# A change to a kernel

A Trainium2 kernel in raw Bass. Each change is traced through the code before it is run; then its result is given, and at the end why.

## The inputs

The reference program's inputs, by name, type and shape:

~~~text
dense_ctx: float32 [1024, 16]
ids: int32 [1024, 32]
tbl_0: float32 [1000, 64]
tbl_1: float32 [125000, 64]
tbl_2: float32 [1000, 64]
tbl_3: float32 [1250, 64]
tbl_4: float32 [1000, 64]
tbl_5: float32 [125000, 64]
tbl_6: float32 [1250, 64]
tbl_7: float32 [1000, 64]
tbl_8: float32 [1250, 64]
tbl_9: float32 [1000, 64]
tbl_10: float32 [12500, 64]
tbl_11: float32 [1000, 64]
tbl_12: float32 [12500, 64]
tbl_13: float32 [1250, 64]
tbl_14: float32 [1250, 64]
tbl_15: float32 [1250, 64]
tbl_16: float32 [12500, 64]
tbl_17: float32 [125000, 64]
tbl_18: float32 [1000, 64]
tbl_19: float32 [1250, 64]
tbl_20: float32 [1000, 64]
tbl_21: float32 [12500, 64]
tbl_22: float32 [1000, 64]
tbl_23: float32 [1000, 64]
tbl_24: float32 [12500, 64]
tbl_25: float32 [1000, 64]
tbl_26: float32 [12500, 64]
tbl_27: float32 [1000, 64]
tbl_28: float32 [1250, 64]
tbl_29: float32 [12500, 64]
tbl_30: float32 [1000, 64]
tbl_31: float32 [1000, 64]
W_top1: float32 [512, 512]
b_top1: float32 [512]
W_top2: float32 [512, 256]
b_top2: float32 [256]
W_top3: float32 [256, 1]
L0_rec_kernel: float32 [64, 496, 64]
~~~

## The kernel

This version passes the check below.

~~~python
import concourse.bass as bass
from concourse import mybir
from contextlib import ExitStack
BATCH, FIELDS, EMBED, CTX = 1024, 32, 64, 16
H1, H2 = 512, 256
P = 128
BT = BATCH // P
HALVES = 2
HB = BATCH // HALVES
FIRST = [0] * (FIELDS + 1)
for _c in range(1, FIELDS):
    FIRST[_c + 1] = FIRST[_c] + (_c + 1) // 2
TILES = FIRST[FIELDS]
BANK_TILES = P // 2
BANKS = TILES // BANK_TILES
GROUP = 4
FIELD_OF = [c for c in range(1, FIELDS) for _ in range((c + 1) // 2)]
SPARE = [c for c in range(1, FIELDS, 2)]
CHUNK = 8
CHUNKS = TILES // CHUNK
K_SLOTS, RAW_SLOTS = 4, 2
ROW_SLOTS = 3
MOV_SLOTS = 2
PSUM_SLOTS = 2
PROD_SLOTS = 8
PAIR_AHEAD, SPLIT_AHEAD = 7, 5
GATHER_BOUND = 12
def pair_at(c):
    if c <= GATHER_BOUND:
        return FIRST[c] - 1
    return max(FIRST[c] - PAIR_AHEAD, FIRST[c - 1] + 1) - 1
def split_at(c):
    if c <= GATHER_BOUND:
        return FIRST[c] - 1
    return max(FIRST[c] - SPLIT_AHEAD, FIRST[c - 1] + 1) - 1
def lo_at(c):
    return min(split_at(c) + 1, FIRST[c] - 1)
def chunk_at(k):
    return -1 if k < K_SLOTS else CHUNK * (k - K_SLOTS + 1) + 1
def pairs_until(c):
    return c // 2 + 1
def build(nc, ids, tables, kmat, ctx_t, w1, b1, w2, b2, w3, out):
    f32, f32r, i32 = mybir.dt.float32, mybir.dt.float32r, mybir.dt.int32
    ALU, ACT = mybir.AluOpType, mybir.ActivationFunctionType
    ctx = ExitStack()
    with ctx:
        def sb(name, shape, dt=f32):
            return ctx.enter_context(nc.sbuf_tensor(name, shape, dt))
        def sem(name):
            return ctx.enter_context(nc.semaphore(name))
        idx = sb("idx", [P, BT * FIELDS], i32)
        rows = sb("rows", [P, ROW_SLOTS, BT, 2, EMBED])
        twice = sb("twice", [P, MOV_SLOTS, BT, 2, EMBED])
        k_raw = sb("k_raw", [P, RAW_SLOTS, CHUNK * P])
        k_split = sb("k_split", [P, K_SLOTS, CHUNK * P], f32r)
        mov_hi = sb("mov_hi", [P, MOV_SLOTS, BATCH], f32r)
        mov_lo = sb("mov_lo", [P, MOV_SLOTS, BATCH], f32r)
        pairs = sb("pairs", [P, FIELDS // 2, BATCH])
        prod = sb("prod", [P, PROD_SLOTS, BATCH])
        z = sb("z", [P, BANKS, BATCH])
        ctx_rows = sb("ctx_rows", [P, BANKS, BATCH])
        ident = sb("ident", [P, P])
        pick = sb("pick", [P, 62])
        w1_sb = sb("w1_sb", [P, BANKS, H1])
        w2_sb = sb("w2_sb", [P, H1 // P, H2])
        w3_sb = sb("w3_sb", [P, H2 // P])
        b1_sb = sb("b1_sb", [P, H1 // P])
        b2_sb = sb("b2_sb", [P, H2 // P])
        y_sb = sb("y_sb", [1, BATCH])
        h1 = prod[:, 0:4, :]
        h2 = prod[:, 4:6, :]
        psum = ctx.enter_context(nc.psum_tensor("psum", [P, 8, HB], f32))
        tile_ps = [psum[:, 2 * s:2 * s + 2, :] for s in range(PSUM_SLOTS)]
        turn_ps = psum[:, 4:6, :].rearrange("p h b -> p (h b)")
        z_ps = psum[:, 6:8, :]
        idx_loaded = sem("idx_loaded")
        rows_loaded = [sem(f"rows_loaded{s}") for s in range(2 * ROW_SLOTS)]
        raw_loaded = [sem(f"raw_loaded{s}") for s in range(RAW_SLOTS)]
        weights_loaded = sem("weights_loaded")
        ctx_zeroed = sem("ctx_zeroed")
        ctx_loaded = sem("ctx_loaded")
        ident_blank = sem("ident_blank")
        pick_blank = sem("pick_blank")
        consts_set = sem("consts_set")
        k_hi_done = sem("k_hi_done")
        k_lo_done = sem("k_lo_done")
        doubled = sem("doubled")
        pair_turned = sem("pair_turned")
        field_turned = sem("field_turned")
        pair_done = sem("pair_done")
        mov_hi_done = sem("mov_hi_done")
        mov_lo_done = sem("mov_lo_done")
        tile_done = sem("tile_done")
        prod_done = sem("prod_done")
        summed = sem("summed")
        z_done = sem("z_done")
        h1_ps_done = sem("h1_ps_done")
        h1_done = sem("h1_done")
        h2_ps_done = sem("h2_ps_done")
        h2_done = sem("h2_done")
        y_ps_done = sem("y_ps_done")
        y_done = sem("y_done")
        stored = sem("stored")
        block = ctx.enter_context(nc.Block())
        @block.sync
        def _(sp):
            sp.dma_start(idx[:, :], ids).then_inc(idx_loaded, 16)
            for k in range(CHUNKS):
                if k >= RAW_SLOTS:
                    sp.wait_ge(k_lo_done, k - RAW_SLOTS + 1)
                for half in range(2):
                    sp.dma_start(k_raw[64 * half:64 * half + 64, k % RAW_SLOTS, :],
                                 kmat[:, k * CHUNK * P:(k + 1) * CHUNK * P]).then_inc(raw_loaded[k % RAW_SLOTS], 16)
                if k == 3:
                    for dst, src in ((w1_sb[:, :, :], w1.rearrange("(k p) f -> p k f", p=P)),
                                     (w2_sb[:, :, :], w2.rearrange("(k p) f -> p k f", p=P)),
                                     (w3_sb[:, :], w3), (b1_sb[:, :], b1), (b2_sb[:, :], b2)):
                        sp.dma_start(dst, src).then_inc(weights_loaded, 16)
                    sp.wait_ge(ctx_zeroed, 1)
                    for n, c in enumerate(SPARE):
                        tile = FIRST[c + 1] - 1
                        row = 32 * (tile % GROUP) + 2 * (tile % BANK_TILES // GROUP) + 1
                        sp.dma_start(ctx_rows[row:row + 1, tile // BANK_TILES, :],
                                     ctx_t[n:n + 1, :]).then_inc(ctx_loaded, 16)
            sp.wait_ge(y_done, HALVES)
            sp.dma_start(out.rearrange("b one -> one b"), y_sb[:, :]).then_inc(stored, 16)
            sp.wait_ge(stored, 16)
        @block.gpsimd
        def _(pool):
            nc.gpsimd.memset(ident[:, :], 0.0).then_inc(ident_blank, 1)
            pool.wait_ge(ident_blank, 1)
            nc.gpsimd.affine_select(out=ident[:, :], in_=ident[:, :], compare_op=ALU.not_equal, fill=1.0, base=0,
                                    pattern=[[-1, P]], channel_multiplier=1).then_inc(consts_set, 1)
            pool.wait_ge(idx_loaded, 16)
            for f in range(FIELDS):
                if f >= 2 * ROW_SLOTS:
                    before = f - 2 * ROW_SLOTS
                    pool.wait_ge(pair_turned, pairs_until(before))
                    if before:
                        pool.wait_ge(doubled, before)
                for t in range(BT):
                    nc.gpsimd.indirect_dma_start(
                        out=rows[:, f // 2 % ROW_SLOTS, t, f % 2, :], out_offset=None, in_=tables[f],
                        in_offset=bass.IndirectOffsetOnAxis(ap=idx[:, f * BT + t:f * BT + t + 1], axis=0),
                    ).then_inc(rows_loaded[f % (2 * ROW_SLOTS)], 16)
        @block.tensor
        def _(pe):
            def transpose_pair(c):
                for f in (c - 1, c):
                    pe.wait_ge(rows_loaded[f % (2 * ROW_SLOTS)], 16 * BT * (f // (2 * ROW_SLOTS) + 1))
                if c > 1:
                    pe.wait_ge(mov_lo_done, c - 1)
                for t in range(BT):
                    two_fields = rows[:, c // 2 % ROW_SLOTS, t, :, :].rearrange("p f j -> p (f j)")
                    last = nc.tensor.transpose(turn_ps[:, t * P:(t + 1) * P], two_fields, ident[:, :])
                last.then_inc(pair_turned, 1)
            def transpose_field(c):
                pe.wait_ge(doubled, c)
                if c % 2:
                    pe.wait_ge(pair_done, pairs_until(c))
                else:
                    pe.wait_ge(mov_lo_done, c - 1)
                for t in range(BT):
                    same_field = twice[:, c % MOV_SLOTS, t, :, :].rearrange("p f j -> p (f j)")
                    last = nc.tensor.transpose(turn_ps[:, t * P:(t + 1) * P], same_field, ident[:, :])
                last.then_inc(field_turned, 1)
            def prepare(after):
                for c in range(1, FIELDS):
                    if c % 2 and pair_at(c) == after:
                        transpose_pair(c)
                    if split_at(c) == after:
                        transpose_field(c)
            def sum_group(group, half):
                bank_first = group % (BANK_TILES // GROUP) == 0
                if bank_first:
                    pe.wait_ge(z_done, HALVES * (group // (BANK_TILES // GROUP)))
                t = group % (BANK_TILES // GROUP)
                pe.wait_ge(prod_done, GROUP * (group + 1))
                for g in range(GROUP):
                    last = nc.tensor.matmul(z_ps[32 * g:32 * g + 32, half, :], pick[:, 30 - 2 * t:62 - 2 * t],
                                            prod[:, (GROUP * group + g) % PROD_SLOTS, half * HB:(half + 1) * HB],
                                            start=bank_first, stop=t == BANK_TILES // GROUP - 1)
                last.then_inc(summed, 1)
            pe.wait_ge(consts_set, 3)
            prepare(-1)
            for n in range(TILES):
                c = FIELD_OF[n]
                if n == FIRST[c]:
                    pe.wait_ge(mov_lo_done, c)
                if n % CHUNK == 0:
                    pe.wait_ge(k_lo_done, n // CHUNK + 1)
                if n >= PSUM_SLOTS:
                    pe.wait_ge(prod_done, n - PSUM_SLOTS + 1)
                k_tile = k_split[:, n // CHUNK % K_SLOTS, n % CHUNK * P:(n % CHUNK + 1) * P]
                for half in range(HALVES):
                    b = slice(half * HB, (half + 1) * HB)
                    nc.tensor.matmul(tile_ps[n % PSUM_SLOTS][:, half, :], k_tile, mov_hi[:, c % MOV_SLOTS, b],
                                     start=True, stop=False)
                    last = nc.tensor.matmul(tile_ps[n % PSUM_SLOTS][:, half, :], k_tile, mov_lo[:, c % MOV_SLOTS, b],
                                            start=False, stop=True)
                last.then_inc(tile_done, 1)
                if n % GROUP in (1, 3) and n >= GROUP:
                    sum_group(n // GROUP - 1, n % GROUP // 2)
                prepare(n)
            for half in range(HALVES):
                sum_group(TILES // GROUP - 1, half)
            pe.wait_ge(weights_loaded, 5 * 16)
            pe.wait_ge(z_done, HALVES * BANKS)
            pe.wait_ge(prod_done, TILES)
            for half in range(HALVES):
                b = slice(half * HB, (half + 1) * HB)
                for m in range(H1 // P):
                    for k in range(BANKS):
                        last = nc.tensor.matmul(psum[:, 4 * half + m, :], w1_sb[:, k, m * P:(m + 1) * P], z[:, k, b],
                                                start=k == 0, stop=k == BANKS - 1)
                    last.then_inc(h1_ps_done, 1)
            for half in range(HALVES):
                b = slice(half * HB, (half + 1) * HB)
                pe.wait_ge(h1_done, H1 // P * (half + 1))
                for m in range(H2 // P):
                    for k in range(H1 // P):
                        last = nc.tensor.matmul(psum[:, 4 * half + m, :], w2_sb[:, k, m * P:(m + 1) * P], h1[:, k, b],
                                                start=k == 0, stop=k == H1 // P - 1)
                    last.then_inc(h2_ps_done, 1)
            for half in range(HALVES):
                b = slice(half * HB, (half + 1) * HB)
                pe.wait_ge(h2_done, H2 // P * (half + 1))
                for k in range(H2 // P):
                    last = nc.tensor.matmul(psum[0:1, 4 * half + 2, :], w3_sb[:, k:k + 1], h2[:, k, b],
                                            start=k == 0, stop=k == H2 // P - 1)
                last.then_inc(y_ps_done, 1)
        @block.scalar
        def _(act):
            def round_chunk(k):
                act.wait_ge(raw_loaded[k % RAW_SLOTS], 32 * (k // RAW_SLOTS + 1))
                if k >= K_SLOTS:
                    act.wait_ge(tile_done, CHUNK * (k - K_SLOTS + 1))
                nc.scalar.copy(k_split[:, k % K_SLOTS, :], k_raw[:, k % RAW_SLOTS, :]).then_inc(k_hi_done, 1)
            def double_field(c):
                act.wait_ge(rows_loaded[c % (2 * ROW_SLOTS)], 16 * BT * (c // (2 * ROW_SLOTS) + 1))
                if c > MOV_SLOTS:
                    act.wait_ge(field_turned, c - MOV_SLOTS)
                field = rows[:, c // 2 % ROW_SLOTS, :, c % 2, :]
                nc.scalar.copy(twice[:, c % MOV_SLOTS, :, :, :],
                               field.unsqueeze(2).broadcast_to([P, BT, 2, EMBED])).then_inc(doubled, 1)
            def keep_pair(c):
                act.wait_ge(pair_turned, pairs_until(c))
                nc.scalar.copy(pairs[:, c // 2, :], turn_ps).then_inc(pair_done, 1)
            def round_field(c):
                act.wait_ge(field_turned, c)
                if c > MOV_SLOTS:
                    act.wait_ge(tile_done, FIRST[c - MOV_SLOTS + 1])
                nc.scalar.copy(mov_hi[:, c % MOV_SLOTS, :], turn_ps).then_inc(mov_hi_done, 1)
            for n in range(-1, TILES):
                for k in range(CHUNKS):
                    if chunk_at(k) - 2 == n or (n == -1 and chunk_at(k) == -1):
                        round_chunk(k)
                for c in range(1, FIELDS):
                    if pair_at(c) == n:
                        double_field(c)
                    if c % 2 and pair_at(c) == n:
                        keep_pair(c)
                    if split_at(c) == n:
                        round_field(c)
            for half in range(HALVES):
                b = slice(half * HB, (half + 1) * HB)
                for m in range(H1 // P):
                    act.wait_ge(h1_ps_done, H1 // P * half + m + 1)
                    nc.scalar.activation(h1[:, m, b], psum[:, 4 * half + m, :], ACT.Relu,
                                         bias=b1_sb[:, m:m + 1]).then_inc(h1_done, 1)
            for half in range(HALVES):
                b = slice(half * HB, (half + 1) * HB)
                for m in range(H2 // P):
                    act.wait_ge(h2_ps_done, H2 // P * half + m + 1)
                    nc.scalar.activation(h2[:, m, b], psum[:, 4 * half + m, :], ACT.Relu,
                                         bias=b2_sb[:, m:m + 1]).then_inc(h2_done, 1)
            for half in range(HALVES):
                act.wait_ge(y_ps_done, half + 1)
                nc.scalar.copy(y_sb[:, half * HB:(half + 1) * HB], psum[0:1, 4 * half + 2, :]).then_inc(y_done, 1)
        @block.vector
        def _(dve):
            def finish_chunk(k):
                dve.wait_ge(k_hi_done, k + 1)
                lo = k_split[64:128, k % K_SLOTS, :]
                nc.vector.tensor_tensor(lo, k_raw[64:128, k % RAW_SLOTS, :], lo.bitcast(f32),
                                        ALU.subtract).then_inc(k_lo_done, 1)
            def finish_field(c):
                dve.wait_ge(mov_hi_done, c)
                nc.vector.tensor_tensor(mov_lo[:, c % MOV_SLOTS, :], turn_ps, mov_hi[:, c % MOV_SLOTS, :].bitcast(f32),
                                        ALU.subtract).then_inc(mov_lo_done, 1)
            def read_bank(bank):
                groups = HALVES * BANK_TILES // GROUP * (bank + 1)
                for half in range(HALVES):
                    b = slice(half * HB, (half + 1) * HB)
                    dve.wait_ge(summed, groups - 1 + half)
                    nc.vector.tensor_tensor(z[:, bank, b], z_ps[:, half, :], ctx_rows[:, bank, b],
                                            ALU.add).then_inc(z_done, 1)
            nc.vector.memset(pick[:, :], 0.0).then_inc(pick_blank, 1)
            dve.wait_ge(pick_blank, 1)
            nc.vector.memset(pick[0:64, 30:31], 1.0).then_inc(consts_set, 1)
            nc.vector.memset(pick[64:128, 31:32], 1.0).then_inc(consts_set, 1)
            nc.vector.memset(ctx_rows[:, :, :], 0.0).then_inc(ctx_zeroed, 1)
            for n in range(-1, TILES):
                if n >= 0:
                    c = FIELD_OF[n]
                    k = n - FIRST[c]
                    dve.wait_ge(tile_done, n + 1)
                    if n == FIRST[c] and c % 2:
                        dve.wait_ge(pair_done, pairs_until(c))
                    if n >= PROD_SLOTS:
                        dve.wait_ge(summed, HALVES * ((n - PROD_SLOTS) // GROUP + 1))
                    nc.vector.tensor_tensor(prod[:, n % PROD_SLOTS, :],
                                            tile_ps[n % PSUM_SLOTS].rearrange("p h b -> p (h b)"), pairs[:, k, :],
                                            ALU.mult).then_inc(prod_done, 1)
                for k in range(CHUNKS):
                    if chunk_at(k) == n:
                        finish_chunk(k)
                for c in range(1, FIELDS):
                    if lo_at(c) == n:
                        finish_field(c)
                if n % BANK_TILES == GROUP - 1 and n > GROUP:
                    if n < 2 * BANK_TILES:
                        dve.wait_ge(ctx_loaded, 16 * len(SPARE))
                    read_bank(n // BANK_TILES - 1)
            read_bank(BANKS - 1)
def kernel(ids, dense_ctx, W_top1, b_top1, W_top2, b_top2, W_top3, L0_rec_kernel, **tables):
    import numpy as np
    import concourse.bacc as bacc
    from concourse.bass_utils import run_bass_kernel_spmd
    slots, spare = [], []
    for c in range(1, FIELDS):
        for r in range(c + c % 2):
            if r < c:
                slots.append(r * FIELDS - r * (r + 1) // 2 + c - r - 1)
            else:
                spare.append(len(slots))
                slots.append(-1)
    kept = np.array([s for s, p in enumerate(slots) if p >= 0])
    pair = np.array([p for p in slots if p >= 0])
    K = np.asarray(L0_rec_kernel)
    kmat = np.zeros((EMBED, len(slots), EMBED), K.dtype)
    kmat[:, kept] = K[:, pair]
    tile = np.arange(len(slots)) // 2
    place = P * (tile // BANK_TILES) + 32 * (tile % GROUP) + 2 * (tile % BANK_TILES // GROUP) + np.arange(len(slots)) % 2
    W1 = np.asarray(W_top1)
    w1 = np.zeros_like(W1)
    w1[place[kept]] = W1[pair]
    w1[place[np.array(spare)]] = W1[len(pair):]
    arrays = {
        "ids": np.ascontiguousarray(np.asarray(ids).reshape(BT, P, FIELDS).transpose(1, 2, 0).reshape(P, FIELDS * BT)),
        "kmat": kmat.reshape(EMBED, -1),
        "ctx_t": np.ascontiguousarray(np.asarray(dense_ctx).T),
        "w1": w1,
        "b1": np.ascontiguousarray(np.asarray(b_top1).reshape(-1, P).T),
        "w2": np.ascontiguousarray(np.asarray(W_top2)),
        "b2": np.ascontiguousarray(np.asarray(b_top2).reshape(-1, P).T),
        "w3": np.ascontiguousarray(np.asarray(W_top3).reshape(-1, P).T),
    }
    for f in range(FIELDS):
        arrays[f"tbl_{f}"] = np.ascontiguousarray(np.asarray(tables[f"tbl_{f}"]))
    nc = bacc.Bacc("TRN2", target_bir_lowering=False, num_devices=1)
    ap = {name: nc.dram_tensor(f"{name}_dram", a.shape, mybir.dt.from_np(a.dtype), kind="ExternalInput").ap()
          for name, a in arrays.items()}
    out = nc.dram_tensor("y_dram", (BATCH, 1), mybir.dt.float32, kind="ExternalOutput").ap()
    build(nc, ap["ids"], [ap[f"tbl_{f}"] for f in range(FIELDS)], ap["kmat"], ap["ctx_t"],
          ap["w1"], ap["b1"], ap["w2"], ap["b2"], ap["w3"], out)
    result = run_bass_kernel_spmd(nc, [{f"{name}_dram": a for name, a in arrays.items()}], core_ids=[0])
    return result.results[0]["y_dram"]
~~~

## The check

Each version is built for the chip and then run in the instruction-level simulator with its race detector on. The run must end, and the outputs must be finite and agree with the reference within bounds. A version can fail by a data race, a semaphore race, a deadlock, NaN or inf, wrong values, a read of memory that it has not written, or a refusal by the build. The simulator fills memory that was never written with NaN and refuses most reads of bytes that still belong to an earlier tile.

## Change 1, to the kernel above

~~~diff
--- before.py
+++ after.py
@@ -14,31 +14,85 @@
 BANK_TILES = P // 2
 BANKS = TILES // BANK_TILES
 GROUP = 4
-FIELD_OF = [c for c in range(1, FIELDS) for _ in range((c + 1) // 2)]
+BANK_GROUPS = BANK_TILES // 4
+GROUP = 4
+GROUPS = TILES // GROUP
 SPARE = [c for c in range(1, FIELDS, 2)]
+HT = BT // HALVES
+C0 = 20
 CHUNK = 8
 CHUNKS = TILES // CHUNK
-K_SLOTS, RAW_SLOTS = 4, 2
+K_SLOTS = -(-FIRST[C0] // CHUNK)
+RAW_SLOTS = 2
 ROW_SLOTS = 3
 MOV_SLOTS = 2
-PSUM_SLOTS = 2
+PSUM_SLOTS = 3
 PROD_SLOTS = 8
-PAIR_AHEAD, SPLIT_AHEAD = 7, 5
-GATHER_BOUND = 12
-def pair_at(c):
-    if c <= GATHER_BOUND:
-        return FIRST[c] - 1
-    return max(FIRST[c] - PAIR_AHEAD, FIRST[c - 1] + 1) - 1
-def split_at(c):
-    if c <= GATHER_BOUND:
-        return FIRST[c] - 1
-    return max(FIRST[c] - SPLIT_AHEAD, FIRST[c - 1] + 1) - 1
-def lo_at(c):
-    return min(split_at(c) + 1, FIRST[c] - 1)
-def chunk_at(k):
-    return -1 if k < K_SLOTS else CHUNK * (k - K_SLOTS + 1) + 1
-def pairs_until(c):
-    return c // 2 + 1
+STEPS = ([(c, (0,)) for c in range(1, C0)] + [(c, (1,)) for c in range(1, C0)]
+         + [(c, (0, 1)) for c in range(C0, FIELDS)])
+LOADS = ([(f, (0,)) for f in range(C0)] + [(f, (1,)) for f in range(C0)]
+         + [(f, (0, 1)) for f in range(C0, FIELDS)])
+LOAD_OF = [LOADS.index(step) for step in STEPS]
+UNITS = [(s, n) for s, (c, _) in enumerate(STEPS) for n in range(FIRST[c], FIRST[c + 1])]
+UNIT_OF = {(n, h): u for u, (s, n) in enumerate(UNITS) for h in STEPS[s][1]}
+FIRST_UNIT = [next(u for u, (s, _) in enumerate(UNITS) if s == step) for step in range(len(STEPS))] + [len(UNITS)]
+CHUNK_FIRST = [min(u for u, (_, n) in enumerate(UNITS) if n // CHUNK == k) for k in range(CHUNKS)]
+CHUNK_LAST = [max(u for u, (_, n) in enumerate(UNITS) if n // CHUNK == k) for k in range(CHUNKS)]
+def plan():
+    after = [[] for _ in range(len(UNITS) + 8)]
+    def put(u, *step):
+        after[max(u, 0)].append(step)
+    for s, (c, halves) in enumerate(STEPS):
+        first, before = FIRST_UNIT[s], FIRST_UNIT[max(s - 1, 0)] + 1
+        waits_for_gather = len(halves) == 1 and c <= (PACED[halves[0]])
+        pair_lead, field_lead, lo_lead = (0, 0, 0) if waits_for_gather else LEAD[len(halves)]
+        at = max(first - pair_lead, min(before, first))
+        put(at, "double", s)
+        if c % 2:
+            put(at, "pair", s)
+        at = max(first - field_lead, min(before, first))
+        put(at, "field", s)
+        put(max(first - lo_lead, at), "lo", s)
+    for k in range(CHUNKS):
+        at = CHUNK_FIRST[k] - CHUNK_LEAD
+        if k >= K_SLOTS:
+            at = max(at, CHUNK_LAST[k - K_SLOTS] + 2)
+        put(at, "round", k)
+        put(max(at + 2, 0) if at > 0 else 0, "finish", k)
+    for g in range(GROUPS):
+        for h in range(HALVES):
+            u = UNIT_OF[GROUP * g + GROUP - 1, h]
+            both = len(STEPS[UNITS[u][0]][1]) == 2
+            u += 3 if h == 0 or not both else 5
+            put(min(u, len(UNITS)), "sum", g, h)
+            if g % BANK_GROUPS == BANK_GROUPS - 1:
+                put(min(u, len(UNITS)), "read", g // BANK_GROUPS, h)
+    order = []
+    for u in range(len(after)):
+        order += after[u]
+        if u < len(UNITS):
+            order.append(("tile", u))
+    return order
+PACED = (14, 14)
+LEAD = {1: (12, 9, 8), 2: (8, 6, 5)}
+CHUNK_LEAD = 20
+ORDER = plan()
+NUMBER = {}
+for _step in ORDER:
+    NUMBER[_step] = sum(1 for k in NUMBER if k[0] == _step[0]) + 1
+PSUM_USES = [step for step in ORDER if step[0] in ("tile", "pair", "field")]
+PSUM_SLOT = {step: n % PSUM_SLOTS for n, step in enumerate(PSUM_USES)}
+CTX_TILES = [FIRST[c + 1] - 1 for c in SPARE]
+assert [k[1] for k in ORDER if k[0] == "field"] == list(range(len(STEPS)))
+assert [k[1] for k in ORDER if k[0] == "finish"] == list(range(CHUNKS))
+def pairs_until(load):
+    return load // 2 + 1
+def steps_until(load):
+    return sum(1 for n in LOAD_OF if n <= load)
+def rows_count(load):
+    return 16 * HT * sum(len(LOADS[n][1]) for n in range(load % (2 * ROW_SLOTS), load + 1, 2 * ROW_SLOTS))
+def spans(halves):
+    return slice(halves[0] * HB, (halves[-1] + 1) * HB)
 def build(nc, ids, tables, kmat, ctx_t, w1, b1, w2, b2, w3, out):
     f32, f32r, i32 = mybir.dt.float32, mybir.dt.float32r, mybir.dt.int32
     ALU, ACT = mybir.AluOpType, mybir.ActivationFunctionType
@@ -50,7 +104,7 @@
             return ctx.enter_context(nc.semaphore(name))
         idx = sb("idx", [P, BT * FIELDS], i32)
         rows = sb("rows", [P, ROW_SLOTS, BT, 2, EMBED])
-        twice = sb("twice", [P, MOV_SLOTS, BT, 2, EMBED])
+        twice = sb("twice", [P, BT, 2, EMBED])
         k_raw = sb("k_raw", [P, RAW_SLOTS, CHUNK * P])
         k_split = sb("k_split", [P, K_SLOTS, CHUNK * P], f32r)
         mov_hi = sb("mov_hi", [P, MOV_SLOTS, BATCH], f32r)
@@ -58,32 +112,36 @@
         pairs = sb("pairs", [P, FIELDS // 2, BATCH])
         prod = sb("prod", [P, PROD_SLOTS, BATCH])
         z = sb("z", [P, BANKS, BATCH])
-        ctx_rows = sb("ctx_rows", [P, BANKS, BATCH])
         ident = sb("ident", [P, P])
         pick = sb("pick", [P, 62])
-        w1_sb = sb("w1_sb", [P, BANKS, H1])
-        w2_sb = sb("w2_sb", [P, H1 // P, H2])
         w3_sb = sb("w3_sb", [P, H2 // P])
         b1_sb = sb("b1_sb", [P, H1 // P])
         b2_sb = sb("b2_sb", [P, H2 // P])
-        y_sb = sb("y_sb", [1, BATCH])
+        w1_sb = k_raw[:, :, :].rearrange("p s (k f) -> p (s k) f", f=H1)
+        w2_sb = rows[:, :, :, :, :].rearrange("p s t f j -> p (s t f j)")[:, 0:H1 // P * H2].rearrange(
+            "p (k f) -> p k f", f=H2)
         h1 = prod[:, 0:4, :]
         h2 = prod[:, 4:6, :]
+        y_sb = prod[0:1, 6, :]
         psum = ctx.enter_context(nc.psum_tensor("psum", [P, 8, HB], f32))
-        tile_ps = [psum[:, 2 * s:2 * s + 2, :] for s in range(PSUM_SLOTS)]
-        turn_ps = psum[:, 4:6, :].rearrange("p h b -> p (h b)")
-        z_ps = psum[:, 6:8, :]
+        z_ps = psum[:, 2 * PSUM_SLOTS:2 * PSUM_SLOTS + HALVES, :]
+        def slot(step, width):
+            s = 2 * PSUM_SLOT[step]
+            return psum[:, s:s + 2, :].rearrange("p h b -> p (h b)")[:, 0:width]
         idx_loaded = sem("idx_loaded")
         rows_loaded = [sem(f"rows_loaded{s}") for s in range(2 * ROW_SLOTS)]
         raw_loaded = [sem(f"raw_loaded{s}") for s in range(RAW_SLOTS)]
-        weights_loaded = sem("weights_loaded")
-        ctx_zeroed = sem("ctx_zeroed")
+        small_loaded = sem("small_loaded")
+        w1_loaded = sem("w1_loaded")
+        w2_loaded = sem("w2_loaded")
         ctx_loaded = sem("ctx_loaded")
+        last_ctx_loaded = sem("last_ctx_loaded")
         ident_blank = sem("ident_blank")
         pick_blank = sem("pick_blank")
         consts_set = sem("consts_set")
         k_hi_done = sem("k_hi_done")
         k_lo_done = sem("k_lo_done")
+        k_lo_done_pool = sem("k_lo_done_pool")
         doubled = sem("doubled")
         pair_turned = sem("pair_turned")
         field_turned = sem("field_turned")
@@ -101,132 +159,173 @@
         y_ps_done = sem("y_ps_done")
         y_done = sem("y_done")
         stored = sem("stored")
+        def wait_k_split(engine, k):
+            if k < K_SLOTS:
+                engine.wait_ge(k_lo_done, k + 1)
+            else:
+                engine.wait_ge(k_lo_done_pool, k - K_SLOTS + 1)
         block = ctx.enter_context(nc.Block())
         @block.sync
         def _(sp):
-            sp.dma_start(idx[:, :], ids).then_inc(idx_loaded, 16)
-            for k in range(CHUNKS):
-                if k >= RAW_SLOTS:
-                    sp.wait_ge(k_lo_done, k - RAW_SLOTS + 1)
+            def load_chunk(k):
                 for half in range(2):
                     sp.dma_start(k_raw[64 * half:64 * half + 64, k % RAW_SLOTS, :],
                                  kmat[:, k * CHUNK * P:(k + 1) * CHUNK * P]).then_inc(raw_loaded[k % RAW_SLOTS], 16)
-                if k == 3:
-                    for dst, src in ((w1_sb[:, :, :], w1.rearrange("(k p) f -> p k f", p=P)),
-                                     (w2_sb[:, :, :], w2.rearrange("(k p) f -> p k f", p=P)),
-                                     (w3_sb[:, :], w3), (b1_sb[:, :], b1), (b2_sb[:, :], b2)):
-                        sp.dma_start(dst, src).then_inc(weights_loaded, 16)
-                    sp.wait_ge(ctx_zeroed, 1)
-                    for n, c in enumerate(SPARE):
-                        tile = FIRST[c + 1] - 1
-                        row = 32 * (tile % GROUP) + 2 * (tile % BANK_TILES // GROUP) + 1
-                        sp.dma_start(ctx_rows[row:row + 1, tile // BANK_TILES, :],
-                                     ctx_t[n:n + 1, :]).then_inc(ctx_loaded, 16)
+            sp.dma_start(idx[:, :], ids).then_inc(idx_loaded, 16)
+            for k in range(RAW_SLOTS):
+                load_chunk(k)
+            for dst, src in ((w3_sb[:, :], w3), (b1_sb[:, :], b1), (b2_sb[:, :], b2)):
+                sp.dma_start(dst, src).then_inc(small_loaded, 16)
+            for step in ORDER:
+                if step[0] == "finish" and step[1] + RAW_SLOTS < CHUNKS:
+                    wait_k_split(sp, step[1])
+                    load_chunk(step[1] + RAW_SLOTS)
+                if step[0] == "read":
+                    bank, h = step[1:]
+                    sp.wait_ge(z_done, NUMBER[step])
+                    for n, tile in enumerate(CTX_TILES):
+                        if tile // BANK_TILES == bank:
+                            row = 32 * (tile % GROUP) + 2 * (tile % BANK_TILES // GROUP) + 1
+                            sp.dma_start(z[row:row + 1, bank, spans((h,))], ctx_t[n:n + 1, spans((h,))]).then_inc(
+                                last_ctx_loaded if bank == BANKS - 1 else ctx_loaded, 16)
+                    if bank == BANKS - 2 and h == HALVES - 1:
+                        sp.wait_ge(pair_turned, pairs_until(len(LOADS) - 1))
+                        sp.wait_ge(doubled, len(STEPS))
+                        sp.dma_start(w2_sb, w2.rearrange("(k p) f -> p k f", p=P)).then_inc(w2_loaded, 16)
+                if step == ("finish", CHUNKS - 1):
+                    wait_k_split(sp, CHUNKS - 1)
+                    sp.dma_start(w1_sb, w1.rearrange("(k p) f -> p k f", p=P)).then_inc(w1_loaded, 16)
             sp.wait_ge(y_done, HALVES)
-            sp.dma_start(out.rearrange("b one -> one b"), y_sb[:, :]).then_inc(stored, 16)
+            sp.dma_start(out.rearrange("b one -> one b"), y_sb).then_inc(stored, 16)
             sp.wait_ge(stored, 16)
         @block.gpsimd
         def _(pool):
+            def gather(load):
+                f, halves = LOADS[load]
+                before = load - 2 * ROW_SLOTS
+                if before >= 0:
+                    pool.wait_ge(pair_turned, pairs_until(before))
+                    if steps_until(before):
+                        pool.wait_ge(doubled, steps_until(before))
+                for h in halves:
+                    for t in range(h * HT, (h + 1) * HT):
+                        nc.gpsimd.indirect_dma_start(
+                            out=rows[:, load // 2 % ROW_SLOTS, t, load % 2, :], out_offset=None, in_=tables[f],
+                            in_offset=bass.IndirectOffsetOnAxis(ap=idx[:, f * BT + t:f * BT + t + 1], axis=0),
+                        ).then_inc(rows_loaded[load % (2 * ROW_SLOTS)], 16)
+            pool.wait_ge(idx_loaded, 16)
+            gather(0)
+            gather(1)
             nc.gpsimd.memset(ident[:, :], 0.0).then_inc(ident_blank, 1)
             pool.wait_ge(ident_blank, 1)
             nc.gpsimd.affine_select(out=ident[:, :], in_=ident[:, :], compare_op=ALU.not_equal, fill=1.0, base=0,
                                     pattern=[[-1, P]], channel_multiplier=1).then_inc(consts_set, 1)
-            pool.wait_ge(idx_loaded, 16)
-            for f in range(FIELDS):
-                if f >= 2 * ROW_SLOTS:
-                    before = f - 2 * ROW_SLOTS
-                    pool.wait_ge(pair_turned, pairs_until(before))
-                    if before:
-                        pool.wait_ge(doubled, before)
-                for t in range(BT):
-                    nc.gpsimd.indirect_dma_start(
-                        out=rows[:, f // 2 % ROW_SLOTS, t, f % 2, :], out_offset=None, in_=tables[f],
-                        in_offset=bass.IndirectOffsetOnAxis(ap=idx[:, f * BT + t:f * BT + t + 1], axis=0),
-                    ).then_inc(rows_loaded[f % (2 * ROW_SLOTS)], 16)
+            for load in range(2, 2 * ROW_SLOTS):
+                gather(load)
+            for step in ORDER:
+                if step[0] == "field":
+                    load = LOAD_OF[step[1]]
+                    for n in ((load - 1, load) if load % 2 else ()):
+                        if n + 2 * ROW_SLOTS < len(LOADS):
+                            gather(n + 2 * ROW_SLOTS)
+                if step[0] == "finish" and step[1] >= K_SLOTS:
+                    k = step[1]
+                    pool.wait_ge(k_hi_done, k + 1)
+                    lo = k_split[64:128, k % K_SLOTS, :]
+                    nc.gpsimd.tensor_tensor(lo, k_raw[64:128, k % RAW_SLOTS, :], lo.bitcast(f32),
+                                            ALU.subtract).then_inc(k_lo_done_pool, 1)
         @block.tensor
         def _(pe):
-            def transpose_pair(c):
-                for f in (c - 1, c):
-                    pe.wait_ge(rows_loaded[f % (2 * ROW_SLOTS)], 16 * BT * (f // (2 * ROW_SLOTS) + 1))
-                if c > 1:
-                    pe.wait_ge(mov_lo_done, c - 1)
-                for t in range(BT):
-                    two_fields = rows[:, c // 2 % ROW_SLOTS, t, :, :].rearrange("p f j -> p (f j)")
-                    last = nc.tensor.transpose(turn_ps[:, t * P:(t + 1) * P], two_fields, ident[:, :])
+            def wait_slot(step):
+                n = PSUM_USES.index(step) - PSUM_SLOTS
+                if n >= 0:
+                    done = {"tile": prod_done, "pair": pair_done, "field": mov_lo_done}[PSUM_USES[n][0]]
+                    pe.wait_ge(done, NUMBER[PSUM_USES[n]])
+            def transpose_pair(step):
+                load, halves = LOAD_OF[step[1]], STEPS[step[1]][1]
+                for n in (load - 1, load):
+                    pe.wait_ge(rows_loaded[n % (2 * ROW_SLOTS)], rows_count(n))
+                wait_slot(step)
+                for n, t in enumerate(range(halves[0] * HT, (halves[-1] + 1) * HT)):
+                    two_fields = rows[:, load // 2 % ROW_SLOTS, t, :, :].rearrange("p f j -> p (f j)")
+                    last = nc.tensor.transpose(slot(step, BATCH)[:, n * P:(n + 1) * P], two_fields, ident[:, :])
                 last.then_inc(pair_turned, 1)
-            def transpose_field(c):
-                pe.wait_ge(doubled, c)
-                if c % 2:
-                    pe.wait_ge(pair_done, pairs_until(c))
-                else:
-                    pe.wait_ge(mov_lo_done, c - 1)
-                for t in range(BT):
-                    same_field = twice[:, c % MOV_SLOTS, t, :, :].rearrange("p f j -> p (f j)")
-                    last = nc.tensor.transpose(turn_ps[:, t * P:(t + 1) * P], same_field, ident[:, :])
+            def transpose_field(step):
+                pe.wait_ge(doubled, step[1] + 1)
+                wait_slot(step)
+                for n in range(HT * len(STEPS[step[1]][1])):
+                    same_field = twice[:, n, :, :].rearrange("p f j -> p (f j)")
+                    last = nc.tensor.transpose(slot(step, BATCH)[:, n * P:(n + 1) * P], same_field, ident[:, :])
                 last.then_inc(field_turned, 1)
-            def prepare(after):
-                for c in range(1, FIELDS):
-                    if c % 2 and pair_at(c) == after:
-                        transpose_pair(c)
-                    if split_at(c) == after:
-                        transpose_field(c)
-            def sum_group(group, half):
-                bank_first = group % (BANK_TILES // GROUP) == 0
-                if bank_first:
-                    pe.wait_ge(z_done, HALVES * (group // (BANK_TILES // GROUP)))
-                t = group % (BANK_TILES // GROUP)
-                pe.wait_ge(prod_done, GROUP * (group + 1))
-                for g in range(GROUP):
-                    last = nc.tensor.matmul(z_ps[32 * g:32 * g + 32, half, :], pick[:, 30 - 2 * t:62 - 2 * t],
-                                            prod[:, (GROUP * group + g) % PROD_SLOTS, half * HB:(half + 1) * HB],
-                                            start=bank_first, stop=t == BANK_TILES // GROUP - 1)
+            def make_tile(step):
+                u = step[1]
+                s, tile = UNITS[u]
+                halves = STEPS[s][1]
+                if u == FIRST_UNIT[s]:
+                    pe.wait_ge(mov_lo_done, s + 1)
+                if u == CHUNK_FIRST[tile // CHUNK]:
+                    wait_k_split(pe, tile // CHUNK)
+                wait_slot(step)
+                k_tile = k_split[:, tile // CHUNK % K_SLOTS, tile % CHUNK * P:(tile % CHUNK + 1) * P]
+                for n in range(len(halves)):
+                    b = slice(n * HB, (n + 1) * HB)
+                    nc.tensor.matmul(slot(step, BATCH)[:, b], k_tile, mov_hi[:, s % MOV_SLOTS, b],
+                                     start=True, stop=False)
+                    last = nc.tensor.matmul(slot(step, BATCH)[:, b], k_tile, mov_lo[:, s % MOV_SLOTS, b],
+                                            start=False, stop=True)
+                last.then_inc(tile_done, 1)
+            def sum_group(step):
+                group, h = step[1:]
+                t = group % BANK_GROUPS
+                if t == 0 and group:
+                    pe.wait_ge(z_done, NUMBER["read", group // BANK_GROUPS - 1, h])
+                units = [UNIT_OF[GROUP * group + g, h] for g in range(GROUP)]
+                pe.wait_ge(prod_done, units[-1] + 1)
+                for g, u in enumerate(units):
+                    n = STEPS[UNITS[u][0]][1].index(h)
+                    last = nc.tensor.matmul(z_ps[32 * g:32 * g + 32, h, :], pick[:, 30 - 2 * t:62 - 2 * t],
+                                            prod[:, u % PROD_SLOTS, n * HB:(n + 1) * HB],
+                                            start=t == 0, stop=t == BANK_GROUPS - 1)
                 last.then_inc(summed, 1)
             pe.wait_ge(consts_set, 3)
-            prepare(-1)
-            for n in range(TILES):
-                c = FIELD_OF[n]
-                if n == FIRST[c]:
-                    pe.wait_ge(mov_lo_done, c)
-                if n % CHUNK == 0:
-                    pe.wait_ge(k_lo_done, n // CHUNK + 1)
-                if n >= PSUM_SLOTS:
-                    pe.wait_ge(prod_done, n - PSUM_SLOTS + 1)
-                k_tile = k_split[:, n // CHUNK % K_SLOTS, n % CHUNK * P:(n % CHUNK + 1) * P]
-                for half in range(HALVES):
-                    b = slice(half * HB, (half + 1) * HB)
-                    nc.tensor.matmul(tile_ps[n % PSUM_SLOTS][:, half, :], k_tile, mov_hi[:, c % MOV_SLOTS, b],
-                                     start=True, stop=False)
-                    last = nc.tensor.matmul(tile_ps[n % PSUM_SLOTS][:, half, :], k_tile, mov_lo[:, c % MOV_SLOTS, b],
-                                            start=False, stop=True)
-                last.then_inc(tile_done, 1)
-                if n % GROUP in (1, 3) and n >= GROUP:
-                    sum_group(n // GROUP - 1, n % GROUP // 2)
-                prepare(n)
+            for step in ORDER:
+                if step[0] == "pair":
+                    transpose_pair(step)
+                if step[0] == "field":
+                    transpose_field(step)
+                if step[0] == "tile":
+                    make_tile(step)
+                if step[0] == "sum":
+                    sum_group(step)
+            def layer1(half, m, k):
+                return nc.tensor.matmul(psum[:, 4 * half + m, :], w1_sb[:, k, m * P:(m + 1) * P],
+                                        z[:, k, spans((half,))], start=k == 0, stop=k == BANKS - 1)
+            pe.wait_ge(w1_loaded, 16)
+            pe.wait_ge(prod_done, len(UNITS))
+            pe.wait_ge(ctx_loaded, 16 * HALVES * sum(t // BANK_TILES < BANKS - 1 for t in CTX_TILES))
+            for m in range(H1 // P):
+                for k in range(BANKS - 1):
+                    layer1(0, m, k)
+            pe.wait_ge(last_ctx_loaded, 16 * HALVES * sum(t // BANK_TILES == BANKS - 1 for t in CTX_TILES))
+            for m in range(H1 // P):
+                layer1(0, m, BANKS - 1).then_inc(h1_ps_done, 1)
+            for m in range(H1 // P):
+                for k in range(BANKS):
+                    last = layer1(1, m, k)
+                last.then_inc(h1_ps_done, 1)
+            pe.wait_ge(w2_loaded, 16)
+            pe.wait_ge(small_loaded, 3 * 16)
             for half in range(HALVES):
-                sum_group(TILES // GROUP - 1, half)
-            pe.wait_ge(weights_loaded, 5 * 16)
-            pe.wait_ge(z_done, HALVES * BANKS)
-            pe.wait_ge(prod_done, TILES)
-            for half in range(HALVES):
-                b = slice(half * HB, (half + 1) * HB)
-                for m in range(H1 // P):
-                    for k in range(BANKS):
-                        last = nc.tensor.matmul(psum[:, 4 * half + m, :], w1_sb[:, k, m * P:(m + 1) * P], z[:, k, b],
-                                                start=k == 0, stop=k == BANKS - 1)
-                    last.then_inc(h1_ps_done, 1)
-            for half in range(HALVES):
-                b = slice(half * HB, (half + 1) * HB)
                 pe.wait_ge(h1_done, H1 // P * (half + 1))
                 for m in range(H2 // P):
                     for k in range(H1 // P):
-                        last = nc.tensor.matmul(psum[:, 4 * half + m, :], w2_sb[:, k, m * P:(m + 1) * P], h1[:, k, b],
-                                                start=k == 0, stop=k == H1 // P - 1)
+                        last = nc.tensor.matmul(psum[:, 4 * half + m, :], w2_sb[:, k, m * P:(m + 1) * P],
+                                                h1[:, k, spans((half,))], start=k == 0, stop=k == H1 // P - 1)
                     last.then_inc(h2_ps_done, 1)
             for half in range(HALVES):
-                b = slice(half * HB, (half + 1) * HB)
                 pe.wait_ge(h2_done, H2 // P * (half + 1))
                 for k in range(H2 // P):
-                    last = nc.tensor.matmul(psum[0:1, 4 * half + 2, :], w3_sb[:, k:k + 1], h2[:, k, b],
+                    last = nc.tensor.matmul(psum[0:1, 4 * half + 2, :], w3_sb[:, k:k + 1], h2[:, k, spans((half,))],
                                             start=k == 0, stop=k == H2 // P - 1)
                 last.then_inc(y_ps_done, 1)
         @block.scalar
@@ -234,49 +333,57 @@
             def round_chunk(k):
                 act.wait_ge(raw_loaded[k % RAW_SLOTS], 32 * (k // RAW_SLOTS + 1))
                 if k >= K_SLOTS:
-                    act.wait_ge(tile_done, CHUNK * (k - K_SLOTS + 1))
+                    act.wait_ge(tile_done, CHUNK_LAST[k - K_SLOTS] + 1)
                 nc.scalar.copy(k_split[:, k % K_SLOTS, :], k_raw[:, k % RAW_SLOTS, :]).then_inc(k_hi_done, 1)
-            def double_field(c):
-                act.wait_ge(rows_loaded[c % (2 * ROW_SLOTS)], 16 * BT * (c // (2 * ROW_SLOTS) + 1))
-                if c > MOV_SLOTS:
-                    act.wait_ge(field_turned, c - MOV_SLOTS)
-                field = rows[:, c // 2 % ROW_SLOTS, :, c % 2, :]
-                nc.scalar.copy(twice[:, c % MOV_SLOTS, :, :, :],
-                               field.unsqueeze(2).broadcast_to([P, BT, 2, EMBED])).then_inc(doubled, 1)
-            def keep_pair(c):
-                act.wait_ge(pair_turned, pairs_until(c))
-                nc.scalar.copy(pairs[:, c // 2, :], turn_ps).then_inc(pair_done, 1)
-            def round_field(c):
-                act.wait_ge(field_turned, c)
-                if c > MOV_SLOTS:
-                    act.wait_ge(tile_done, FIRST[c - MOV_SLOTS + 1])
-                nc.scalar.copy(mov_hi[:, c % MOV_SLOTS, :], turn_ps).then_inc(mov_hi_done, 1)
-            for n in range(-1, TILES):
-                for k in range(CHUNKS):
-                    if chunk_at(k) - 2 == n or (n == -1 and chunk_at(k) == -1):
-                        round_chunk(k)
-                for c in range(1, FIELDS):
-                    if pair_at(c) == n:
-                        double_field(c)
-                    if c % 2 and pair_at(c) == n:
-                        keep_pair(c)
-                    if split_at(c) == n:
-                        round_field(c)
+            def double_field(s):
+                load, halves = LOAD_OF[s], STEPS[s][1]
+                act.wait_ge(rows_loaded[load % (2 * ROW_SLOTS)], rows_count(load))
+                if s:
+                    act.wait_ge(field_turned, s)
+                tiles = HT * len(halves)
+                field = rows[:, load // 2 % ROW_SLOTS, halves[0] * HT:(halves[-1] + 1) * HT, load % 2, :]
+                nc.scalar.copy(twice[:, 0:tiles, :, :],
+                               field.unsqueeze(2).broadcast_to([P, tiles, 2, EMBED])).then_inc(doubled, 1)
+            def keep_pair(step):
+                c, halves = STEPS[step[1]]
+                act.wait_ge(pair_turned, NUMBER[step])
+                nc.scalar.copy(pairs[:, c // 2, spans(halves)], slot(step, HB * len(halves))).then_inc(pair_done, 1)
+            def round_field(step):
+                s = step[1]
+                act.wait_ge(field_turned, s + 1)
+                if s >= MOV_SLOTS:
+                    act.wait_ge(tile_done, FIRST_UNIT[s - MOV_SLOTS + 1])
+                width = HB * len(STEPS[s][1])
+                nc.scalar.copy(mov_hi[:, s % MOV_SLOTS, 0:width], slot(step, width)).then_inc(mov_hi_done, 1)
+            def read_bank(step):
+                bank, h = step[1:]
+                act.wait_ge(summed, NUMBER["sum", BANK_GROUPS * (bank + 1) - 1, h])
+                nc.scalar.copy(z[:, bank, spans((h,))], z_ps[:, h, :]).then_inc(z_done, 1)
+            for step in ORDER:
+                if step[0] == "round":
+                    round_chunk(step[1])
+                if step[0] == "double":
+                    double_field(step[1])
+                if step[0] == "pair":
+                    keep_pair(step)
+                if step[0] == "field":
+                    round_field(step)
+                if step[0] == "read":
+                    read_bank(step)
+            act.wait_ge(small_loaded, 3 * 16)
             for half in range(HALVES):
-                b = slice(half * HB, (half + 1) * HB)
                 for m in range(H1 // P):
                     act.wait_ge(h1_ps_done, H1 // P * half + m + 1)
-                    nc.scalar.activation(h1[:, m, b], psum[:, 4 * half + m, :], ACT.Relu,
+                    nc.scalar.activation(h1[:, m, spans((half,))], psum[:, 4 * half + m, :], ACT.Relu,
                                          bias=b1_sb[:, m:m + 1]).then_inc(h1_done, 1)
             for half in range(HALVES):
-                b = slice(half * HB, (half + 1) * HB)
                 for m in range(H2 // P):
                     act.wait_ge(h2_ps_done, H2 // P * half + m + 1)
-                    nc.scalar.activation(h2[:, m, b], psum[:, 4 * half + m, :], ACT.Relu,
+                    nc.scalar.activation(h2[:, m, spans((half,))], psum[:, 4 * half + m, :], ACT.Relu,
                                          bias=b2_sb[:, m:m + 1]).then_inc(h2_done, 1)
             for half in range(HALVES):
                 act.wait_ge(y_ps_done, half + 1)
-                nc.scalar.copy(y_sb[:, half * HB:(half + 1) * HB], psum[0:1, 4 * half + 2, :]).then_inc(y_done, 1)
+                nc.scalar.copy(y_sb[:, spans((half,))], psum[0:1, 4 * half + 2, :]).then_inc(y_done, 1)
         @block.vector
         def _(dve):
             def finish_chunk(k):
@@ -284,45 +391,36 @@
                 lo = k_split[64:128, k % K_SLOTS, :]
                 nc.vector.tensor_tensor(lo, k_raw[64:128, k % RAW_SLOTS, :], lo.bitcast(f32),
                                         ALU.subtract).then_inc(k_lo_done, 1)
-            def finish_field(c):
-                dve.wait_ge(mov_hi_done, c)
-                nc.vector.tensor_tensor(mov_lo[:, c % MOV_SLOTS, :], turn_ps, mov_hi[:, c % MOV_SLOTS, :].bitcast(f32),
+            def finish_field(s):
+                dve.wait_ge(mov_hi_done, s + 1)
+                width = HB * len(STEPS[s][1])
+                hi = mov_hi[:, s % MOV_SLOTS, 0:width].bitcast(f32)
+                nc.vector.tensor_tensor(mov_lo[:, s % MOV_SLOTS, 0:width], slot(("field", s), width), hi,
                                         ALU.subtract).then_inc(mov_lo_done, 1)
-            def read_bank(bank):
-                groups = HALVES * BANK_TILES // GROUP * (bank + 1)
-                for half in range(HALVES):
-                    b = slice(half * HB, (half + 1) * HB)
-                    dve.wait_ge(summed, groups - 1 + half)
-                    nc.vector.tensor_tensor(z[:, bank, b], z_ps[:, half, :], ctx_rows[:, bank, b],
-                                            ALU.add).then_inc(z_done, 1)
+            def multiply(step):
+                u = step[1]
+                s, tile = UNITS[u]
+                c, halves = STEPS[s]
+                dve.wait_ge(tile_done, u + 1)
+                if u == FIRST_UNIT[s] and c % 2:
+                    dve.wait_ge(pair_done, NUMBER["pair", s])
+                if u >= PROD_SLOTS:
+                    old_step, old_tile = UNITS[u - PROD_SLOTS]
+                    dve.wait_ge(summed, NUMBER["sum", old_tile // GROUP, STEPS[old_step][1][-1]])
+                width = HB * len(halves)
+                nc.vector.tensor_tensor(prod[:, u % PROD_SLOTS, 0:width], slot(step, width),
+                                        pairs[:, tile - FIRST[c], spans(halves)], ALU.mult).then_inc(prod_done, 1)
             nc.vector.memset(pick[:, :], 0.0).then_inc(pick_blank, 1)
             dve.wait_ge(pick_blank, 1)
             nc.vector.memset(pick[0:64, 30:31], 1.0).then_inc(consts_set, 1)
             nc.vector.memset(pick[64:128, 31:32], 1.0).then_inc(consts_set, 1)
-            nc.vector.memset(ctx_rows[:, :, :], 0.0).then_inc(ctx_zeroed, 1)
-            for n in range(-1, TILES):
-                if n >= 0:
-                    c = FIELD_OF[n]
-                    k = n - FIRST[c]
-                    dve.wait_ge(tile_done, n + 1)
-                    if n == FIRST[c] and c % 2:
-                        dve.wait_ge(pair_done, pairs_until(c))
-                    if n >= PROD_SLOTS:
-                        dve.wait_ge(summed, HALVES * ((n - PROD_SLOTS) // GROUP + 1))
-                    nc.vector.tensor_tensor(prod[:, n % PROD_SLOTS, :],
-                                            tile_ps[n % PSUM_SLOTS].rearrange("p h b -> p (h b)"), pairs[:, k, :],
-                                            ALU.mult).then_inc(prod_done, 1)
-                for k in range(CHUNKS):
-                    if chunk_at(k) == n:
-                        finish_chunk(k)
-                for c in range(1, FIELDS):
-                    if lo_at(c) == n:
-                        finish_field(c)
-                if n % BANK_TILES == GROUP - 1 and n > GROUP:
-                    if n < 2 * BANK_TILES:
-                        dve.wait_ge(ctx_loaded, 16 * len(SPARE))
-                    read_bank(n // BANK_TILES - 1)
-            read_bank(BANKS - 1)
+            for step in ORDER:
+                if step[0] == "finish" and step[1] < K_SLOTS:
+                    finish_chunk(step[1])
+                if step[0] == "lo":
+                    finish_field(step[1])
+                if step[0] == "tile":
+                    multiply(step)
 def kernel(ids, dense_ctx, W_top1, b_top1, W_top2, b_top2, W_top3, L0_rec_kernel, **tables):
     import numpy as np
     import concourse.bacc as bacc
~~~

### Trace

1. The diff, hunk by hunk.
- Constants: `STEPS`, `LOADS`, `UNITS`, `plan()`, `ORDER`, `NUMBER`, `PSUM_SLOT`; `K_SLOTS` becomes ceil(100/8) = 13 and `PSUM_SLOTS` 3.
- Buffers: one `twice`, no `ctx_rows`; `w1_sb` aliases `k_raw`, `w2_sb` aliases `rows`, `y_sb` aliases `prod[0:1, 6]`; `z_ps` is banks 6 and 7.
- Sync: chunk, context, w1 and w2 loads follow `ORDER`.
- Pool: gathers follow "field" steps, and Pool finishes chunks 13 to 31.
- Tensor, scalar and vector queues walk `ORDER`; scalar now reads the z banks, and context goes into `z` by DMA.

2. Sizes. `FIRST[20]` = 100 and `TILES` = 256. `STEPS` has 19 + 19 + 12 = 50 entries, `LOADS` has 52, and `UNITS` has 100 + 100 + 156 = 356. SBUF bytes per partition: 1024 + 12288 + 4096 + 8192 + 53248 + 16384 (both mov) + 65536 + 32768 + 16384 + 512 + 248 + 32 = 210712. The Trainium skill's SBUF page leaves about 208 KiB, so about 2,100 bytes remain. The removed 8192 + 4096 + 4096 + 4096 + 16384 (w1, w2, y, one `twice`, `ctx_rows`) equal nine extra k slots, 36864, so the total is unchanged.

3. Does `plan()` run in a legal order? `PACED`, `LEAD` and `CHUNK_LEAD` are bound before `ORDER = plan()`. For s = 0 everything lands at 0. For s = 14 (c = 15), first = 56 and before = 50, so double, pair, field and lo all land at 50, in that put order. For s = 49, first = 340 and before = 326, so double and pair land at 332, field at 334 and lo at 335. Fields stay in step order and both asserts hold.

4. Rows. Can a gather overwrite rows still being read? `gather(n + 6)` waits `pair_turned` and `doubled` for load n. Load 20 is field 0 again: `pairs_until(20)` = 11, the pair made by loads 20 and 21, and `steps_until(20)` = 19. Each consumer first waits for `rows_count`, so no two gathers on one semaphore overlap. That closes the slot reuse.

5. PSUM slots. `wait_slot` waits for the consumer of the use three earlier. A field at 47-style lead is followed by one tile before its "lo" in the next bucket, so no third use precedes it. `mov_lo_done` follows both the scalar and vector reads of the slot. The z banks use quadrant outputs with `start=t == 0`, separate from other groups, and the first group of the next bank waits on `z_done`. No two engines meet there.

6. Products. `multiply(u)` waits for the sum of the group holding u − 8. For a group ending at e, the latest sum is at e + 5 and is in `ORDER` before tile e + 5, the first reuse. At the 99/100 boundary groups are whole (100/4 = 25). This is satisfied.

7. k slots. Chunk 13 reuses slot 0 after `tile_done` ≥ 108, with `CHUNK_LAST[0]` = 107. Round 13 is at 184 and its finish at 186, on Pool, after `k_hi_done` 14. Both inputs and the output are SBUF, which Pool can reach. SP reloads a raw slot only after `wait_k_split`.

8. Does every wait on SP concern something earlier in `ORDER`? The w2 load does not follow a step of its own: under `if bank == BANKS - 2 and h == HALVES - 1` SP runs `sp.wait_ge(pair_turned, pairs_until(len(LOADS) - 1))` and `sp.wait_ge(doubled, len(STEPS))`. The values are pairs_until(51) = 26 and 50. Pairs number 10 + 10 + 6 = 26, so both are met only by step s = 49, at position 332.

9. Where is `("read", 2, 1)`? Group 47 ends at tile 191, unit 291; it is a two-half step and h = 1, so u = 291 + 5 = 296. SP therefore stands at 296 until position 332 has run on scalar and tensor.

10. What has SP loaded by then? It loads chunk k + 2 at "finish" k. For late chunks `CHUNK_FIRST` = 100 + 8k, round is at 80 + 8k and finish at 82 + 8k. Finish 26 is at 290, so chunk 28 has been issued. Finish 27 is at 298, behind the blocked read, so chunk 29 has not.

11. Does anything before 332 need chunk 29? Round 29 is at 80 + 232 = 312. Scalar runs `act.wait_ge(raw_loaded[k % RAW_SLOTS], 32 * (k // RAW_SLOTS + 1))`, that is `raw_loaded[1]` ≥ 32 × 15 = 480. Odd chunks 1 to 27 have given 14 × 32 = 448. The missing 32 come only from `load_chunk(29)` on SP.

12. The cycle: SP at 296 waits for `doubled` = 50; that increment is scalar's `double_field(49)` at 332; scalar is held at 312 by `raw_loaded[1]`; its increments lie after SP's held wait. Scalar's stream is in program order, so the double cannot pass the round. No timing avoids this.

13. Remaining places. `w1_sb` is loaded at finish 31, after `k_lo_done_pool` 19, when both raw slots are spent. `w2_sb` covers exactly rows slot 0. `y_sb` and `h1`/`h2` use different product slots. Context rows land in `z` only after the scalar copy. None of these produces an earlier fault.

14. Weighing: the buffer, PSUM and semaphore counts hold up to position 296, while the w2 wait on SP closes a loop with the chunk-29 load on every schedule. The forecast is a run that stops with SP, scalar and then the other engines waiting.

Verdict before the run: it deadlocks (chance of passing: 3 in 100).

### Result

The version failed with a data race.

~~~text
RaceCondition: Serialization hazard (Pool instruction with Q7 core 4 reading SBUF partitions 64-79 then Pool instruction with Q7 core 0 reading SBUF partitions 64-79): the earlier instruction completes at semaphore $103 >= 576 and engine Pool has only waited for $103 >= 448 when the current instruction issues; two Q7 cores both reading, or both writing, the same 16 SBUF partitions at the same time can corrupt data and hang the Pool engine (seen on trn2 hardware). Make the Pool engine wait for the earlier instruction's completion before it issues the current one.
Earlier instruction:
I-882 :  PL DMACopy out=[dt.float32@rows_set+1920:[[3072, 128], [1, 64]]] in=[dt.float32@tbl_24_dram_set:[[64, 12500], [1, 64]], dt.int32@idx_set+199:[[256, 128], [1, 1]], R[Pool_last_index_880]] queue=qPoolDynamic mode=Copy oob_is_err=True cce_op=AluOpType.bypass single_packet=False ant_dge_precooked=False  update:S[rows_loaded2]+=16
Current instruction:
I-910 :  PL TensorTensor wait:S[k_hi_done]>=14 out=[dt.float32r@k_split_set+851968:[[13312, 64], [1, 1024]]] in=[dt.float32@k_raw_set+132096:[[2048, 64], [1, 1024]], dt.float32@k_split_set+851968:[[13312, 64], [1, 1024]]] op=AluOpType.subtract  update:S[k_lo_done_pool]++1
~~~

## Trying a fix

Load 44 gathers `tbl_24`; its last gather brings `rows_loaded2` to 7 × 64 + 128 = 576, while Pool has only 448. Core 4 may still read `idx` partitions 64-79 when chunk 13's subtraction (`k_hi_done` ≥ 14) issues. The change's `k_split[64:128, ...]` and `k_raw[64:128, ...]` on Pool count cores from partition 64, so core 0 reads 64-79. A repair that keeps the subtraction on Pool must align or separate the cores. Waits would be needed in both directions; starting at 0 aligns them. `round_chunk` fills both halves and `twice` duplicates the field, so hi and lo may swap halves. Steps 8 to 12 also find a real deadlock: SP at 296 needs `doubled` 50, behind chunk 29. Moving the w2 load past the last bank read cures it.

~~~diff
--- before.py
+++ after.py
@@ -189,5 +189,5 @@
                             sp.dma_start(z[row:row + 1, bank, spans((h,))], ctx_t[n:n + 1, spans((h,))]).then_inc(
                                 last_ctx_loaded if bank == BANKS - 1 else ctx_loaded, 16)
-                    if bank == BANKS - 2 and h == HALVES - 1:
+                    if bank == BANKS - 1 and h == HALVES - 1:
                         sp.wait_ge(pair_turned, pairs_until(len(LOADS) - 1))
                         sp.wait_ge(doubled, len(STEPS))
@@ -232,6 +232,6 @@
                     k = step[1]
                     pool.wait_ge(k_hi_done, k + 1)
-                    lo = k_split[64:128, k % K_SLOTS, :]
-                    nc.gpsimd.tensor_tensor(lo, k_raw[64:128, k % RAW_SLOTS, :], lo.bitcast(f32),
+                    lo = k_split[0:64, k % K_SLOTS, :]
+                    nc.gpsimd.tensor_tensor(lo, k_raw[0:64, k % RAW_SLOTS, :], lo.bitcast(f32),
                                             ALU.subtract).then_inc(k_lo_done_pool, 1)
         @block.tensor
~~~

From partition 0, cores 0 to 3 serve the same 16-partition groups in the subtraction as in the gathers, before and after it. The sum over 128 partitions keeps both terms, only in exchanged halves. At the last read SP has issued every chunk, so its two waits need nothing further from SP. Counts and space stay unchanged. The remaining risk is another fault hidden behind the early stop, since nothing past chunk 13 has yet been exercised. Chance of passing: 82 in 100.

The patched version passed the check.

The run confirms a passing program, with both edits together; neither was run alone, and the patched version was not run on a chip. The patch cures the core overlap: the subtraction stays on Pool without added waits. It gives up the early w2 load, which now follows the last bank read and its context loads. The other Pool compute, the `ident` memset and `affine_select`, already starts at partition 0.

## Why change 1 failed

The rule comes from the message: two Q7 cores must not read, or write, the same 16 partitions at once, and the Pool queue's order does not make one instruction wait for the one before. Before the change the chunk subtraction ran on Vector, so no Pool compute started at partition 64. A chip would be exposed too, since the hazard is real on trn2.

The second rule concerns a queue that both waits and loads: a wait on SP must not depend on a step that needs a load SP issues later. The w2 wait broke it. In the kernel before the change SP loaded w2 into its own buffer, with no wait for the pairs or the doubled fields.

The trace in hindsight. Step 7 went wrong: it closed the Pool finish with "Both inputs and the output are SBUF, which Pool can reach". Legality was tested, but not the neighbours on Pool: gathers 44 and 45 are issued at 182, just before the finish at 186, and the only wait between is `pool.wait_ge(k_hi_done, k + 1)`. Those lines show that no gather completion is awaited. The core rule itself is stated by the message. Step 14's claim that the counts hold up to position 296 overlooks this fault, so its forecast and the verdict name a deadlock where the run reported a race.

The deadlock of steps 8 to 12 recounts correctly from the code, but no run showed it, because the race at 186 comes first. The patched version lacks it: SP issues its last chunk load at 314 and meets the w2 wait only at the last read, at 356.

To carry over. When compute moves onto the Pool queue, work out which core serves which 16 partitions in it and in its neighbours there, indirect gathers and other compute alike. Where two different cores would both read, or both write, the same 16 partitions, look for a wait on the earlier instruction's completion before the later one issues.
